# A change to a kernel

A Trainium2 kernel in Tile for eight cores. Each change is traced through the code before it is run; then its result is given, and at the end why.

## The inputs

From the reference program:

~~~python
kernel_name = 'mk_xattn_seq_d1_seqx_r2_80a393'
~~~

The reference program's inputs, by name, type and shape, before any split over the cores:

~~~text
x: bfloat16 [16, 512, 512]
ctx_1024: bfloat16 [16, 512, 512]
L0_xattn_Wq: bfloat16 [512, 512]
L0_xattn_bq: bfloat16 [512]
L0_xattn_Wk: bfloat16 [512, 512]
L0_xattn_bk: bfloat16 [512]
L0_xattn_Wv: bfloat16 [512, 512]
L0_xattn_bv: bfloat16 [512]
L0_xattn_Wo: bfloat16 [512, 512]
L0_xattn_bo: bfloat16 [512]
L0_xattn_ln1_g: bfloat16 [512]
L0_xattn_ln1_b: bfloat16 [512]
L0_xattn_W1: bfloat16 [512, 2048]
L0_xattn_b1: bfloat16 [2048]
L0_xattn_W2: bfloat16 [2048, 512]
L0_xattn_b2: bfloat16 [512]
L0_xattn_ln2_g: bfloat16 [512]
L0_xattn_ln2_b: bfloat16 [512]
~~~

## The kernel

This version passes the check below.

~~~python
from contextlib import ExitStack
import concourse.bass as bass
import concourse.tile as tile
from concourse import mybir
from concourse.libnrt import PhysicalAddress, get_dma_mask_from_physical, logical_to_physical_core_id
from concourse.masks import make_identity
BF = mybir.dt.bfloat16
F32 = mybir.dt.float32
I32 = mybir.dt.int32
AF = mybir.ActivationFunctionType
OP = mybir.AluOpType
ENG = mybir.EngineType
CORES = ("core_a", "core_b", "hbm")
SHIFT = 28.0
SCALE = 1.0 / (32.0 ** 0.5)
RL_LO = 1.7e-38
RL_HI = 1.6e32
VAR_HI = 1e30
ET_BUFS = 7
def input_shard_spec():
    return {"x": (CORES, None, None), "ctx_1024": (CORES, None, None)}
def kernel(tc, ins, outs):
    nc = tc.nc
    out = outs[0][:, :, :].rearrange("(r b) (n p) d -> r b n p d", b=2, p=128)
    x, cx = ins["x"], ins["ctx_1024"]
    W = {k: ins["L0_xattn_" + k] for k in
         ("Wq", "bq", "Wk", "bk", "Wv", "bv", "Wo", "bo", "ln1_g", "ln1_b", "W1", "b1", "W2", "b2", "ln2_g", "ln2_b")}
    with ExitStack() as es:
        P1 = es.enter_context(tc.sbuf_pool(name="const", bufs=1))
        PW = es.enter_context(tc.sbuf_pool(name="work", bufs=3))
        PD = es.enter_context(tc.psum_pool(name="ps_d", bufs=4))
        PS = es.enter_context(tc.psum_pool(name="ps_s", bufs=1))
        early = ExitStack()
        PX = early.enter_context(tc.sbuf_pool(name="early", bufs=1))
        ident = P1.tile([128, 128], BF, name="ident")
        make_identity(nc, ident[:])
        ctile = PX.tile([128, 4, 512], BF, name="ctile")
        cT = [PX.tile([128, 4, 512], BF, name=f"cT{b}") for b in range(2)]
        xT = [PX.tile([128, 4, 512], BF, name=f"xT{b}") for b in range(2)]
        xtile = [P1.tile([128, 4, 512], BF, name=f"xtile{b}") for b in range(2)]
        w = {k: (P1 if k == "Wo" else PX).tile([128, 4, 512], BF, name="w" + k) for k in ("Wq", "Wk", "Wv", "Wo")}
        w1 = P1.tile([128, 4, 2048], BF, name="w1")
        w2 = P1.tile([128, 16, 512], BF, name="w2")
        brow = P1.tile([32, 128], BF, name="brow")
        bc = {}
        def ld(t, src):
            nc.sync.dma_start(out=t[:], in_=src.rearrange("(n p) d -> p n d", p=128))
        def ldbc(k, eng):
            bc[k] = P1.tile([128, 512], BF, name="bc_" + k)
            eng.dma_start(out=bc[k][:], in_=W[k].rearrange("(o d) -> o d", o=1).broadcast_to([128, 512]))
        def ldT(dst, src):
            nc.sync.dma_start_transpose(out=dst[:], in_=src)
        def ldhalves(t, src):
            for i in range(2):
                nc.sync.dma_start(out=t[:, 2 * i:2 * i + 2, :],
                                  in_=src[256 * i:256 * i + 256].rearrange("(n p) d -> p n d", p=128))
        def ldcols(k):
            for i in range(2):
                nc.sync.dma_start(out=w[k][:, :, 256 * i:256 * i + 256],
                                  in_=W[k][:, 256 * i:256 * i + 256].rearrange("(n p) d -> p n d", p=128))
        ldhalves(ctile, cx[0])
        ldcols("Wk")
        for i, k in enumerate(("bk", "bq", "ln1_g", "ln1_b")):
            nc.scalar.dma_start(out=brow[4 * i:4 * i + 4, :], in_=W[k].rearrange("(t p) -> t p", p=128))
        nc.scalar.dma_start(out=brow[16:32, :], in_=W["b1"].rearrange("(t p) -> t p", p=128))
        ldT(xT[0], x[0])
        ldcols("Wq")
        ldbc("bv", nc.sync)
        ld(w["Wv"], W["Wv"])
        ldT(cT[1], cx[1])
        ldT(xT[1], x[1])
        ld(xtile[0], x[0])
        ldbc("bo", nc.sync)
        ld(w["Wo"], W["Wo"])
        ld(xtile[1], x[1])
        for k in ("ln1_g", "ln1_b", "b2"):
            ldbc(k, nc.sync)
        nc.sync.dma_start(out=w1[:], in_=W["W1"].rearrange("(n p) d -> p n d", p=128))
        zero = P1.tile([128, 512], BF, name="zero")
        nc.vector.memset(zero[:], 0.0)
        onec = P1.tile([128, 1], BF, name="onec")
        nc.vector.memset(onec[:], 1.0)
        nshift = P1.tile([128, 1], F32, name="nshift")
        nc.vector.memset(nshift[:], -SHIFT)
        nhalf = P1.tile([128, 1], F32, name="nhalf")
        nc.vector.memset(nhalf[:], -0.5)
        mask = P1.tile([128, 128], BF, name="mask")
        mask0 = P1.tile([128, 128], BF, name="mask0")
        nc.gpsimd.memset(mask[:], 1.0)
        nc.gpsimd.affine_select(out=mask[:], in_=mask[:], pattern=[[1, 128]], compare_op=OP.is_gt,
                                fill=0.0, base=0, channel_multiplier=-1)
        nc.gpsimd.tensor_copy(mask0[:], mask[:])
        nc.gpsimd.memset(mask0[0:1, 0:1], 1.0)
        bcol = P1.tile([128, 32], F32, name="bcol")
        BK, BQ, G1, B1L, BF1 = 0, 4, 8, 12, 16
        V, qT, kT, cN = [], [], [], []
        for b in range(2):
            V.append(PX.tile([128, 4, 16, 33], BF, name=f"V{b}"))
            nc.gpsimd.memset(V[b][:, :, :, 32:33], 1.0)
            qT.append(PX.tile([128, 4, 512], BF, name=f"qT{b}"))
            kT.append(PX.tile([128, 4, 512], BF, name=f"kT{b}"))
            cN.append(P1.tile([128, 4, 512], BF, name=f"cN{b}"))
        rls = P1.tile([128, 8, 16], F32, name="rls")
        mvs = P1.tile([128, 8, 2], F32, name="mvs")
        x1T = [P1.tile([128, 4, 512], BF, name=f"x1T{b}") for b in range(2)]
        x1 = [P1.tile([128, 4, 512], BF, name=f"x1_{b}") for b in range(2)]
        hT = P1.tile([128, 16, 512], BF, name="hT")
        bcb2 = P1.tile([128, 512], BF, name="bcb2")
        last = {}
        def acc(dt=F32):
            return PD.tile([128, 512], dt, name="d")
        def transpose_one(dst, src, n, on_act=False):
            p = acc(BF)
            for t in range(4):
                nc.tensor.transpose(p[:, 128 * t:128 * t + 128], src[:, n, 128 * t:128 * t + 128], ident[:])
            o, i = dst[:, :, 128 * n:128 * n + 128], p[:].rearrange("p (t q) -> p t q", t=4)
            if on_act:
                nc.scalar.copy(o, i)
            else:
                nc.vector.tensor_copy(o, i)
        def proj(dst, wt, src, m, bias, on_act=False, cols=slice(0, 512)):
            p = acc()
            for t in range(4):
                nc.tensor.matmul(p[:, cols], lhsT=wt[:, t, 128 * m:128 * m + 128], rhs=src[:, t, cols],
                                 start=(t == 0), stop=(t == 3))
            if on_act:
                nc.scalar.activation(dst[:, m, cols], p[:, cols], AF.Identity, bias=bcol[:, bias + m:bias + m + 1])
            else:
                nc.vector.tensor_scalar(out=dst[:, m, cols], in0=p[:, cols], scalar1=bcol[:, bias + m:bias + m + 1],
                                        scalar2=None, op0=OP.add)
        def vproj(b, cT, n):
            p = acc()
            for t in range(4):
                nc.tensor.matmul(p[:], lhsT=cT[:, t, 128 * n:128 * n + 128], rhs=w["Wv"][:, t, :],
                                 start=(t == 0), stop=(t == 3))
            nc.vector.tensor_tensor(out=V[b][:, n, :, 0:32], in0=p[:].rearrange("p (h d) -> p h d", d=32),
                                    in1=bc["bv"][:].rearrange("p (h d) -> p h d", d=32), op=OP.add)
        ets = {}
        def score_step(b, items):
            ps = PS.tile([128, 4, 512], F32, name="s")
            e = PX.tile([128, 4, 512], BF, name="et", bufs=ET_BUFS)
            N = 0
            diag = []
            for g, kb, k in items:
                q0 = max(128 * kb, 256 * k)
                w_ = 256 * k + 256 - q0
                for j in range(4):
                    r = 32 * j
                    nc.tensor.matmul(ps[:, j, N:N + w_], lhsT=kT[b][r:r + 32, g, 128 * kb:128 * kb + 128],
                                     rhs=qT[b][r:r + 32, g, q0:q0 + w_], start=True, stop=True)
                if kb >= 2 * k:
                    diag.append((kb, e[:, :, N:N + 128]))
                ets[b, g, kb, k] = (e, N - q0)
                N += w_
            nc.scalar.activation(e[:, :, 0:N], ps[:, :, 0:N], AF.Exp, bias=nshift[:], scale=SCALE)
            def masks():
                for i, (kb, d) in enumerate(diag):
                    mk = mask0 if kb == 0 else mask
                    eng = nc.gpsimd if i == len(diag) - 1 else nc.vector
                    eng.tensor_tensor(out=d, in0=d, in1=mk[:].unsqueeze(1).broadcast_to([128, 4, 128]), op=OP.mult)
            return masks
        def av_half(b, g, k):
            pc = PD.tile([128, 512], F32, name="d")
            for q in range(2):
                qb = 2 * k + q
                for h in range(4):
                    o = pc[:, 132 * q + 33 * h:132 * q + 33 * h + 33]
                    seq = [x for x in (2, 3, 1, 0) if x <= qb]
                    for i, kb in enumerate(seq):
                        e, off = ets[b, g, kb, k]
                        off += 128 * qb
                        nc.tensor.matmul(o, lhsT=e[:, h, off:off + 128], rhs=V[b][:, kb, 4 * g + h, :],
                                         start=(i == 0), stop=(i == len(seq) - 1))
            pv = pc[:, 0:264].rearrange("p (s e) -> p s e", e=33)
            rl = rls[:, 4 * b + g, 8 * k:8 * k + 8]
            nc.vector.reciprocal(rl, pv[:, :, 32])
            nc.vector.tensor_tensor(out=cN[b][:, 2 * k:2 * k + 2, 128 * g:128 * g + 128].rearrange("p q (h d) -> p q h d", d=32),
                                    in0=pv[:, :, 0:32].rearrange("p (q h) d -> p q h d", h=4),
                                    in1=rl.rearrange("p (q h) -> p q h", h=4).unsqueeze(3).broadcast_to([128, 2, 4, 32]),
                                    op=OP.mult)
            if g == 3 and k == 0:
                nc.vector.memset(cN[b][0:1, 0, :], 0.0)
        def safe_attention(b):
            for h in range(16):
                g, r = h // 4, 32 * (h % 4)
                for qb in range(4):
                    nk = 128 * qb + 128
                    ps = PD.tile([128, 512], F32, name="d")
                    nc.tensor.matmul(ps[:, 0:nk], lhsT=qT[b][r:r + 32, g, 128 * qb:128 * qb + 128],
                                     rhs=kT[b][r:r + 32, g, 0:nk], start=True, stop=True)
                    sc = PW.tile([128, 512], F32, name="s1", bufs=4)
                    nc.vector.tensor_copy(sc[:, 0:nk], ps[:, 0:nk])
                    diag = sc[:, 128 * qb:nk]
                    if qb == 0:
                        nc.gpsimd.affine_select(out=diag[:, 1:128], in_=diag[:, 1:128], pattern=[[-1, 127]], compare_op=OP.is_gt,
                                                fill=-1e30, base=-1, channel_multiplier=1)
                    else:
                        nc.gpsimd.affine_select(out=diag, in_=diag, pattern=[[-1, 128]], compare_op=OP.is_gt,
                                                fill=-1e30, base=0, channel_multiplier=1)
                    m = PW.tile([128, 1], F32, name="fm")
                    nc.vector.reduce_max(m[:], sc[:, 0:nk], axis=mybir.AxisListType.X)
                    nc.vector.tensor_scalar(out=m[:], in0=m[:], scalar1=-SCALE, scalar2=None, op0=OP.mult)
                    e = PW.tile([128, 512], BF, name="fe", bufs=2)
                    nc.scalar.activation(e[:, 0:nk], sc[:, 0:nk], AF.Exp, bias=m[:], scale=SCALE)
                    pt = PD.tile([128, 512], BF, name="d")
                    for k in range(qb + 1):
                        nc.tensor.transpose(pt[:, 128 * k:128 * k + 128], e[:, 128 * k:128 * k + 128], ident[:])
                    eT = PW.tile([128, 512], BF, name="y")
                    nc.vector.tensor_copy(eT[:, 0:nk], pt[:, 0:nk])
                    pc = PD.tile([128, 512], F32, name="d")
                    for k in range(qb + 1):
                        nc.tensor.matmul(pc[:, 0:33], lhsT=eT[:, 128 * k:128 * k + 128], rhs=V[b][:, k, h, :],
                                         start=(k == 0), stop=(k == qb))
                    fr = PW.tile([128, 1], F32, name="fr")
                    nc.vector.reciprocal(fr[:], pc[:, 32:33])
                    nc.vector.tensor_scalar(out=cN[b][:, qb, 32 * h:32 * h + 32], in0=pc[:, 0:32],
                                            scalar1=fr[:], scalar2=None, op0=OP.mult)
            nc.vector.memset(cN[b][0:1, 0, :], 0.0)
        def rstd(mv):
            rs = PW.tile([128, 1], F32, name="rs", bufs=5)
            nc.vector.tensor_scalar(out=rs[:], in0=mv[:, 1:2], scalar1=1e-5, scalar2=None, op0=OP.add)
            last[ENG.Pool] = nc.gpsimd.tensor_tensor(out=rs[:], in0=rs[:], in1=nhalf[:], op=OP.pow)
            return rs
        ctxT = [P1.tile([128, 4, 512], BF, name="ctxT")] * 2
        def o_proj(b, n):
            p = acc()
            for t in range(4):
                last[ENG.PE] = nc.tensor.matmul(p[:], lhsT=ctxT[b][:, t, 128 * n:128 * n + 128], rhs=w["Wo"][:, t, :],
                                 start=(t == 0), stop=(t == 3))
            s = PW.tile([128, 512], F32, name="s1", bufs=4)
            nc.vector.tensor_tensor(out=s[:], in0=p[:], in1=xtile[b][:, n, :], op=OP.add)
            st = PW.tile([128, 6], F32, name="st", bufs=4)
            nc.vector.bn_stats(st[:], s[:])
            mv = mvs[:, 4 * b + n, :]
            last[ENG.DVE] = nc.vector.bn_aggr(mv, st[:])
            rs = rstd(mv)
            def norm():
                nc.vector.tensor_scalar(out=cN[b][:, n, :], in0=s[:], scalar1=mv[:, 0:1], scalar2=rs[:],
                                        op0=OP.subtract, op1=OP.mult)
            return norm
        def x_norm(b, n):
            xn = cN[b][:, n, :]
            pt = acc(BF)
            for t in range(4):
                nc.tensor.transpose(pt[:, 128 * t:128 * t + 128], xn[:, 128 * t:128 * t + 128], ident[:])
            for t in range(4):
                o, i = x1T[b][:, t, 128 * n:128 * n + 128], pt[:, 128 * t:128 * t + 128]
                if t % 2 and b == 1:
                    nc.scalar.activation(o, i, AF.Identity, bias=bcol[:, B1L + t:B1L + t + 1], scale=bcol[:, G1 + t:G1 + t + 1])
                else:
                    nc.vector.tensor_scalar(out=o, in0=i, scalar1=bcol[:, G1 + t:G1 + t + 1],
                                            scalar2=bcol[:, B1L + t:B1L + t + 1], op0=OP.mult, op1=OP.add)
        def x1_op(b, n):
            xn = cN[b][:, n, :]
            nc.gpsimd.tensor_tensor(out=x1[b][:, n, :], in0=xn, in1=bc["ln1_g"][:], op=OP.mult)
            nc.gpsimd.tensor_tensor(out=x1[b][:, n, :], in0=x1[b][:, n, :], in1=bcb2[:], op=OP.add)
        def out_proj(b):
            for n in range(4):
                transpose_one(ctxT[b], cN[b], n)
            for n in range(4):
                o_proj(b, n)()
            for n in range(4):
                x_norm(b, n)
            if b == 0:
                for n in range(4):
                    x1_op(b, n)
        def ffn1(b, m, lo=0, hi=512, on_act=True):
            p = acc()
            for t in range(4):
                nc.tensor.matmul(p[:, 0:hi - lo], lhsT=w1[:, t, 128 * m:128 * m + 128], rhs=x1T[b][:, t, lo:hi],
                                 start=(t == 0), stop=(t == 3))
            if on_act:
                last[ENG.Activation] = nc.scalar.activation(hT[:, m, lo:hi], p[:, 0:hi - lo], AF.Relu,
                                                            bias=bcol[:, BF1 + m:BF1 + m + 1])
            else:
                nc.vector.tensor_scalar(out=hT[:, m, lo:hi], in0=p[:, 0:hi - lo], scalar1=bcol[:, BF1 + m:BF1 + m + 1],
                                        scalar2=0.0, op0=OP.add, op1=OP.max)
        yos = {(0, n): P1.tile([128, 512], BF, name=f"yo0{n}") for n in range(4)}
        def ffn2_mm(p, n, lo=0, hi=16):
            for m in range(lo, hi):
                nc.tensor.matmul(p, lhsT=hT[:, m, 128 * n:128 * n + 128], rhs=w2[:, m, :],
                                 start=(m == 0), stop=(m == 15))
        def ffn2_ln(b, n, p):
            s = PW.tile([128, 512], F32, name="s1", bufs=4)
            nc.vector.tensor_tensor(out=s[:], in0=p, in1=x1[b][:, n, :], op=OP.add)
            st = PW.tile([128, 6], F32, name="st", bufs=4)
            nc.vector.bn_stats(st[:], s[:])
            mv = PW.tile([128, 2], F32, name="mv")
            nc.vector.bn_aggr(mv[:], st[:])
            rs = rstd(mv)
            y = PW.tile([128, 512], F32, name="y2")
            nc.vector.scalar_tensor_tensor(out=y[:], in0=s[:], scalar=mv[:, 0:1], in1=bc["ln2_g"][:],
                                           op0=OP.subtract, op1=OP.mult)
            nc.vector.scalar_tensor_tensor(out=yos[b, n][:], in0=y[:], scalar=rs[:], in1=bc["ln2_b"][:],
                                           op0=OP.mult, op1=OP.add)
        def T0(dst, src, n, a=False):
            return lambda: transpose_one(dst, src, n, a)
        def XB(b, n):
            return lambda: nc.gpsimd.tensor_tensor(out=xtile[b][:, n, :], in0=xtile[b][:, n, :], in1=bc["bo"][:], op=OP.add)
        def K(b, m, a=False):
            return lambda: proj(kT[b], w["Wk"], cT[b], m, BK, a)
        def Q(b, m, a=False):
            return lambda: proj(qT[b], w["Wq"], xT[b], m, BQ, a)
        def Qh(b, m, k, a=False):
            return lambda: proj(qT[b], w["Wq"], xT[b], m, BQ, a, slice(256 * k, 256 * k + 256))
        def Vp(b, n):
            return lambda: vproj(b, cT[b], n)
        def AV(b, g, k):
            return lambda: av_half(b, g, k)
        def DT(b, n):
            return lambda: nc.sync.dma_start_transpose(out=ctxT[b][:, :, 128 * n:128 * n + 128], in_=cN[b][:, n, :])
        def DX(b, n):
            return lambda: nc.sync.dma_start_transpose(out=x1T[b][:, :, 128 * n:128 * n + 128], in_=cN[b][:, n, :])
        def XS(b, k):
            def f():
                for t in range(4):
                    o = x1T[b][:, t, 256 * k:256 * k + 256]
                    nc.vector.tensor_scalar(out=o, in0=o, scalar1=bcol[:, G1 + t:G1 + t + 1],
                                            scalar2=bcol[:, B1L + t:B1L + t + 1], op0=OP.mult, op1=OP.add)
            return f
        def O(b, n):
            def f():
                norms[b, n] = o_proj(b, n)
            return f
        norms = {}
        def XN(b, n):
            return lambda: norms[b, n]()
        def X1(n):
            return lambda: x1_op(0, n)
        def F(h, lo, hi, both=True):
            def f():
                for m in range(lo, hi):
                    ffn1(0, m, 256 * h, 256 * h + 256, not both or m % 2 == 1)
            return f
        def BB():
            nc.gpsimd.tensor_tensor(out=bcb2[:], in0=bc["ln1_b"][:], in1=bc["b2"][:], op=OP.add)
        def W2(i):
            return lambda: nc.sync.dma_start(out=w2[:, 4 * i:4 * i + 4, :],
                                             in_=W["W2"][512 * i:512 * i + 512].rearrange("(n p) d -> p n d", p=128))
        def LD2(k):
            return lambda: ldbc(k, nc.sync)
        slots = [
            [Q(0, 1), Vp(0, 0)], [Q(0, 2), Vp(0, 1)], [Q(0, 3), AV(0, 0, 0), Vp(0, 2)], [Vp(0, 3), AV(0, 1, 0), Qh(0, 0, 1), K(1, 0), XB(0, 0)],
            [AV(0, 2, 0), K(1, 1), AV(0, 3, 0), DT(0, 0), DT(0, 1), Qh(1, 0, 0), XB(0, 1)], [K(1, 2), Q(1, 1)],
            [K(1, 3), Q(1, 2)], [O(0, 0), O(0, 1), XN(0, 0), DX(0, 0)], [Q(1, 3), XN(0, 1), DX(0, 1), Vp(1, 0)],
            [Vp(1, 1), AV(0, 0, 1), Qh(1, 0, 1), XB(0, 2), W2(0), W2(1)], [Vp(1, 2), Vp(1, 3), XB(0, 3), XS(0, 0), W2(2), W2(3)],
            [AV(0, 1, 1), F(0, 0, 3)], [AV(0, 2, 1), AV(0, 3, 1), DT(0, 2), DT(0, 3), F(0, 3, 4), LD2("ln2_g"), LD2("ln2_b")],
            [F(0, 4, 7), AV(1, 0, 0), AV(1, 1, 0)], [O(0, 2), AV(1, 2, 0), AV(1, 3, 0), DT(1, 0), DT(1, 1), F(0, 7, 8), XB(1, 0)],
            [O(0, 3), XN(0, 2), DX(0, 2), F(0, 8, 10), XB(1, 1)],
            [F(0, 10, 12), XN(0, 3), DX(0, 3), F(0, 12, 14)], [O(1, 0), F(0, 14, 16)],
            [XS(0, 1), AV(1, 0, 1), O(1, 1), F(1, 0, 1)], [XN(1, 0), DX(1, 0), F(1, 1, 5)],
            [XN(1, 1), DX(1, 1), AV(1, 1, 1), F(1, 5, 8)],
        ]
        kv0, kv1 = [(0, 0), (1, 0)], [(2, 1), (3, 1)]
        def pack(p, q):
            return [[(0, *p), (0, *q), (1, *q)], [(1, *p), (2, *p)], [(2, *q), (3, *p), (3, *q)]]
        full = [[(g, 0, 1), (g, 1, 1)] for g in range(4)]
        h0, h1 = pack(*kv0), pack(*kv1)
        tail = [full[0], full[1], h1[0], full[2], h1[1], full[3], h1[2]]
        steps = [(0, it) for it in [[(g, *kv0[0]), (g, *kv0[1])] for g in range(4)] + tail] + [(1, it) for it in h0 + tail]
        with tc.manual_schedule(engines={ENG.PE, ENG.Pool, ENG.DVE, ENG.SP}):
            pw = PS.tile([128, 4, 512], F32, name="s")
            for _ in range(8):
                nc.tensor.matmul(pw[:, 0, :], lhsT=zero[:, 0:128], rhs=zero[:], start=True, stop=True)
            for n in range(4):
                T0(cT[0], ctile, n, n % 2 == 1)()
            pb = PD.tile([128, 512], BF, name="d")
            nc.tensor.transpose(pb[:, 0:32], brow[:], ident[0:32, 0:32])
            nc.vector.tensor_copy(bcol[:], pb[:, 0:32])
            for k in range(2):
                proj(kT[0], w["Wk"], cT[0], 0, BK, True, slice(256 * k, 256 * k + 256))
            K(0, 1, True)()
            K(0, 2)()
            Qh(0, 0, 0, True)()
            K(0, 3)()
            masks = lambda: None
            for i, fill in enumerate(slots):
                now = score_step(*steps[i])
                masks()
                masks = now
                for f in fill:
                    f()
            masks()
            F(1, 8, 10, False)()
            AV(1, 2, 1)()
            F(1, 10, 11, False)()
            AV(1, 3, 1)()
            DT(1, 2)()
            DT(1, 3)()
            XS(1, 0)()
            XB(1, 2)()
            XB(1, 3)()
            BB()
            c1 = P1.tile([128, 128], F32, name="c1")
            nc.vector.tensor_scalar(out=c1[:], in0=rls[:].rearrange("p a b -> p (a b)"), scalar1=RL_LO, scalar2=None, op0=OP.is_ge)
            cnt = P1.tile([128, 2], F32, name="cnt")
            c2 = P1.tile([128, 128], F32, name="c2")
            nc.vector.scalar_tensor_tensor(out=c2[:], in0=rls[:].rearrange("p a b -> p (a b)"), scalar=RL_HI, in1=c1[:],
                                           op0=OP.is_le, op1=OP.mult, accum_out=cnt[:, 0:1])
            F(1, 11, 16, False)()
            p2 = PS.tile([128, 4, 512], F32, name="s")
            ffn2_mm(p2[:, 0, :], 0, 0, 10)
            O(1, 2)()
            for eng, ins in last.items():
                with tc.issue_after(ins.ins):
                    tc.mark_branch_hint_location("safe", "LikelyTaken", engines=(eng,))
            O(1, 3)()
            ffn2_mm(p2[:, 0, :], 0, 10, 16)
            XN(1, 2)()
            DX(1, 2)()
            XN(1, 3)()
            DX(1, 3)()
            for n in range(4):
                X1(n)()
            c3 = P1.tile([128, 8], F32, name="c3")
            nc.vector.tensor_scalar(out=c3[:], in0=mvs[:, :, 1], scalar1=VAR_HI, scalar2=None, op0=OP.is_le)
            nc.vector.reduce_sum(cnt[:, 1:2], c3[:], axis=mybir.AxisListType.X)
            cntb = P1.tile([128, 2], BF, name="cntb")
            nc.vector.tensor_copy(cntb[:], cnt[:])
            ffn2_mm(p2[:, 1, :], 1)
            pf = PD.tile([128, 512], F32, name="d")
            nc.tensor.matmul(pf[0:1, 0:1], lhsT=cntb[:, 0:1], rhs=onec[:], start=True, stop=False)
            nc.tensor.matmul(pf[0:1, 0:1], lhsT=cntb[:, 1:2], rhs=onec[:], start=False, stop=True)
            bad = P1.tile([1, 1], I32, name="bad")
            flagged = nc.vector.tensor_scalar(out=bad[:], in0=pf[0:1, 0:1], scalar1=128 * 136 - 0.5, scalar2=None, op0=OP.is_lt)
            XS(1, 1)()
            ffn2_mm(p2[:, 2, :], 2)
            SEQS = (ENG.PE, ENG.Activation, ENG.DVE, ENG.Pool)
            flag = nc.values_load(bad[0:1, 0:1], engines=SEQS, min_val=0, max_val=1,
                                  skip_runtime_bounds_check_because="the value is the 0 or 1 of a comparison")
            ffn2_mm(p2[:, 3, :], 3)
        with tc.If(flag != 0, preferred_fallthrough_block=True, label="safe"):
            safe_attention(0)
            safe_attention(1)
            out_proj(0)
            out_proj(1)
            for m in range(16):
                ffn1(0, m)
            for n in range(4):
                ffn2_mm(p2[:, n, :], n)
        early.close()
        PR = es.enter_context(tc.sbuf_pool(name="recv", bufs=1))
        yos.update({(1, n): PR.tile([128, 512], BF, name=f"yo1{n}") for n in range(4)})
        recv = [PR.tile([128, 7, 512], BF, name=f"recv{i}") for i in range(8)]
        with tc.collective(replica_groups=[list(range(8))], shared_outs=[r[:] for r in recv], sems=8) as cc:
            def gather(sem, items, first=False, split=False):
                for arm in tc.SwitchCoreId([ENG.Pool, ENG.SP], n=512):
                    rank = arm.logical % 8
                    node = arm.node_id_4 if hasattr(arm, "node_id_4") else int(arm) // 128
                    if rank == 0:
                        if first:
                            cc.wait_entry_barrier(synchronizes=[r[:] for r in recv])
                        for b, n, c in items:
                            nc.sync.dma_start(out=out[0, b, n][:, c], in_=yos[b, n][:, c])
                        tot = 0
                        for s in range(1, 8):
                            src = logical_to_physical_core_id(arm.logical + s, node & 1, trn_type="TRN2")
                            tot += bin(get_dma_mask_from_physical(src, arm.pa.phys)).count("1")
                        if not split:
                            cc.wait_inc(cc.sems[sem], tot * len(items), acquire=[recv[4 * b + n][:, :, c] for b, n, c in items])
                        for i, (b, n, c) in enumerate(items):
                            if split:
                                cc.wait_inc(cc.sems[sem + i], tot, acquire=[recv[4 * b + n][:, :, c]])
                            nc.sync.dma_start(out=out[1:8, b, n].rearrange("r p d -> p r d")[:, :, c], in_=recv[4 * b + n][:, :, c])
                    else:
                        dst = logical_to_physical_core_id(arm.logical - rank, node & 1, trn_type="TRN2")
                        pa = PhysicalAddress.from_phys(dst)
                        mask_ = get_dma_mask_from_physical(arm.pa.phys, dst)
                        for i, (b, n, c) in enumerate(items):
                            cc.remote_dma(recv[4 * b + n][:, rank - 1, c], yos[b, n][:, c],
                                          remote_sem=cc.sems[sem + i * split],
                                          pid=pa.pnc, routing_id=pa.rid, dma_engine_mask=mask_)
            ALL, LEFT, RIGHT = slice(0, 512), slice(0, 256), slice(256, 512)
            with tc.manual_schedule(engines={ENG.Pool}):
                ffn2_ln(0, 0, p2[:, 0, :])
                ffn2_ln(0, 1, p2[:, 1, :])
                gather(0, [(0, 0, ALL), (0, 1, ALL)], True)
                for n in range(2, 4):
                    ffn2_ln(0, n, p2[:, n, :])
                    gather(n - 1, [(0, n, ALL)])
                for n in range(4):
                    x1_op(1, n)
            for m in range(16):
                ffn1(1, m)
            for n in range(2):
                p = acc()
                ffn2_mm(p[:], n)
                ffn2_ln(1, n, p[:])
                gather(3 + n, [(1, n, ALL)])
            with tc.manual_schedule(engines={ENG.DVE}):
                for n in range(2, 4):
                    s = PW.tile([128, 512], F32, name="s1", bufs=4)
                    st = PW.tile([128, 2, 6], F32, name="st2", bufs=2)
                    for i, c in enumerate((LEFT, RIGHT)):
                        p = acc()
                        for m in range(16):
                            nc.tensor.matmul(p[:, 0:256], lhsT=hT[:, m, 128 * n:128 * n + 128], rhs=w2[:, m, c],
                                             start=(m == 0), stop=(m == 15))
                        nc.vector.tensor_tensor(out=s[:, c], in0=p[:, 0:256], in1=x1[1][:, n, c], op=OP.add)
                        nc.vector.bn_stats(st[:, i, :], s[:, c])
                    mv = PW.tile([128, 2], F32, name="mv")
                    nc.vector.bn_aggr(mv[:], st[:])
                    rs = rstd(mv)
                    y = PW.tile([128, 512], F32, name="y2")
                    for c in (LEFT, RIGHT) if n == 3 else (ALL,):
                        nc.vector.scalar_tensor_tensor(out=y[:, c], in0=s[:, c], scalar=mv[:, 0:1], in1=bc["ln2_g"][:, c],
                                                       op0=OP.subtract, op1=OP.mult)
                        nc.vector.scalar_tensor_tensor(out=yos[1, n][:, c], in0=y[:, c], scalar=rs[:], in1=bc["ln2_b"][:, c],
                                                       op0=OP.mult, op1=OP.add)
                    if n == 2:
                        gather(5, [(1, 2, ALL)])
            gather(6, [(1, 3, LEFT), (1, 3, RIGHT)], split=True)
~~~

## The check

Each version is built for the chip and then run in the instruction-level simulator with its race detector on. The run must end, and the outputs must be finite and agree with the reference within bounds. A version can fail by a data race, a semaphore race, a deadlock, NaN or inf, wrong values, a read of memory that it has not written, or a refusal by the build. The simulator fills memory that was never written with NaN and refuses most reads of bytes that still belong to an earlier tile. Tile gives a tile its slot at its first write; tiles of one tag take their slots in the order in which the code first writes them, while other ready work may be reordered; a deadlock over slots is found when the kernel is built. The race detector takes semaphore waits and drains, with what follows from them, as order. Queue order serves between TensorE's matmuls and transposes, except in the row-tile case below; on another engine it does not order a compute instruction's write after an earlier compute instruction's read, whatever the distance. It also counts as data races, when nothing orders them, two engines on one PSUM bank and 32-partition quadrant, reads included; two matmuls from different row tiles of one tiling mode into one bank and quadrant; and two Pool instructions in which different Q7 cores both read or both write the same 16 partitions, the cores being counted from each operand's start partition. A wait on an engine's compute instruction covers its earlier compute instructions. Most reads of SBUF or PSUM bytes last written under another tensor's name are refused, padding included.

## Change 1, to the kernel above

~~~diff
--- before.py
+++ after.py
@@ -41,7 +41,8 @@
         w = {k: (P1 if k == "Wo" else PX).tile([128, 4, 512], BF, name="w" + k) for k in ("Wq", "Wk", "Wv", "Wo")}
         w1 = P1.tile([128, 4, 2048], BF, name="w1")
         w2 = P1.tile([128, 16, 512], BF, name="w2")
-        brow = P1.tile([32, 128], BF, name="brow")
+        bkrow = P1.tile([4, 128], BF, name="bkrow")
+        brow = P1.tile([28, 128], BF, name="brow")
         bc = {}
         def ld(t, src):
             nc.sync.dma_start(out=t[:], in_=src.rearrange("(n p) d -> p n d", p=128))
@@ -50,21 +51,20 @@
             eng.dma_start(out=bc[k][:], in_=W[k].rearrange("(o d) -> o d", o=1).broadcast_to([128, 512]))
         def ldT(dst, src):
             nc.sync.dma_start_transpose(out=dst[:], in_=src)
-        def ldhalves(t, src):
-            for i in range(2):
-                nc.sync.dma_start(out=t[:, 2 * i:2 * i + 2, :],
-                                  in_=src[256 * i:256 * i + 256].rearrange("(n p) d -> p n d", p=128))
-        def ldcols(k):
-            for i in range(2):
-                nc.sync.dma_start(out=w[k][:, :, 256 * i:256 * i + 256],
-                                  in_=W[k][:, 256 * i:256 * i + 256].rearrange("(n p) d -> p n d", p=128))
-        ldhalves(ctile, cx[0])
-        ldcols("Wk")
-        for i, k in enumerate(("bk", "bq", "ln1_g", "ln1_b")):
+        def ldcols(k, i):
+            nc.sync.dma_start(out=w[k][:, :, 256 * i:256 * i + 256],
+                              in_=W[k][:, 256 * i:256 * i + 256].rearrange("(n p) d -> p n d", p=128))
+        for i in range(2):
+            nc.sync.dma_start(out=ctile[:, 2 * i:2 * i + 2, :],
+                              in_=cx[0][256 * i:256 * i + 256].rearrange("(n p) d -> p n d", p=128))
+            ldcols("Wk", i)
+        nc.scalar.dma_start(out=bkrow[:], in_=W["bk"].rearrange("(t p) -> t p", p=128))
+        for i, k in enumerate(("bq", "ln1_g", "ln1_b")):
             nc.scalar.dma_start(out=brow[4 * i:4 * i + 4, :], in_=W[k].rearrange("(t p) -> t p", p=128))
-        nc.scalar.dma_start(out=brow[16:32, :], in_=W["b1"].rearrange("(t p) -> t p", p=128))
+        nc.scalar.dma_start(out=brow[12:28, :], in_=W["b1"].rearrange("(t p) -> t p", p=128))
         ldT(xT[0], x[0])
-        ldcols("Wq")
+        ldcols("Wq", 0)
+        ldcols("Wq", 1)
         ldbc("bv", nc.sync)
         ld(w["Wv"], W["Wv"])
         ldT(cT[1], cx[1])
@@ -91,8 +91,9 @@
                                 fill=0.0, base=0, channel_multiplier=-1)
         nc.gpsimd.tensor_copy(mask0[:], mask[:])
         nc.gpsimd.memset(mask0[0:1, 0:1], 1.0)
-        bcol = P1.tile([128, 32], F32, name="bcol")
-        BK, BQ, G1, B1L, BF1 = 0, 4, 8, 12, 16
+        bkcol = P1.tile([128, 4], F32, name="bkcol")
+        bcol = P1.tile([128, 28], F32, name="bcol")
+        BQ, G1, B1L, BF1 = 0, 4, 8, 12
         V, qT, kT, cN = [], [], [], []
         for b in range(2):
             V.append(PX.tile([128, 4, 16, 33], BF, name=f"V{b}"))
@@ -119,14 +120,15 @@
             else:
                 nc.vector.tensor_copy(o, i)
         def proj(dst, wt, src, m, bias, on_act=False, cols=slice(0, 512)):
+            bias = bias[:, m:m + 1]
             p = acc()
             for t in range(4):
                 nc.tensor.matmul(p[:, cols], lhsT=wt[:, t, 128 * m:128 * m + 128], rhs=src[:, t, cols],
                                  start=(t == 0), stop=(t == 3))
             if on_act:
-                nc.scalar.activation(dst[:, m, cols], p[:, cols], AF.Identity, bias=bcol[:, bias + m:bias + m + 1])
+                nc.scalar.activation(dst[:, m, cols], p[:, cols], AF.Identity, bias=bias)
             else:
-                nc.vector.tensor_scalar(out=dst[:, m, cols], in0=p[:, cols], scalar1=bcol[:, bias + m:bias + m + 1],
+                nc.vector.tensor_scalar(out=dst[:, m, cols], in0=p[:, cols], scalar1=bias,
                                         scalar2=None, op0=OP.add)
         def vproj(b, cT, n):
             p = acc()
@@ -205,7 +207,7 @@
                     pt = PD.tile([128, 512], BF, name="d")
                     for k in range(qb + 1):
                         nc.tensor.transpose(pt[:, 128 * k:128 * k + 128], e[:, 128 * k:128 * k + 128], ident[:])
-                    eT = PW.tile([128, 512], BF, name="y")
+                    eT = PW.tile([128, 512], BF, name="y", bufs=2)
                     nc.vector.tensor_copy(eT[:, 0:nk], pt[:, 0:nk])
                     pc = PD.tile([128, 512], F32, name="d")
                     for k in range(qb + 1):
@@ -298,11 +300,11 @@
         def XB(b, n):
             return lambda: nc.gpsimd.tensor_tensor(out=xtile[b][:, n, :], in0=xtile[b][:, n, :], in1=bc["bo"][:], op=OP.add)
         def K(b, m, a=False):
-            return lambda: proj(kT[b], w["Wk"], cT[b], m, BK, a)
+            return lambda: proj(kT[b], w["Wk"], cT[b], m, bkcol, a)
         def Q(b, m, a=False):
-            return lambda: proj(qT[b], w["Wq"], xT[b], m, BQ, a)
+            return lambda: proj(qT[b], w["Wq"], xT[b], m, bcol[:, BQ:BQ + 4], a)
         def Qh(b, m, k, a=False):
-            return lambda: proj(qT[b], w["Wq"], xT[b], m, BQ, a, slice(256 * k, 256 * k + 256))
+            return lambda: proj(qT[b], w["Wq"], xT[b], m, bcol[:, BQ:BQ + 4], a, slice(256 * k, 256 * k + 256))
         def Vp(b, n):
             return lambda: vproj(b, cT[b], n)
         def AV(b, g, k):
@@ -344,12 +346,12 @@
             [AV(0, 2, 0), K(1, 1), AV(0, 3, 0), DT(0, 0), DT(0, 1), Qh(1, 0, 0), XB(0, 1)], [K(1, 2), Q(1, 1)],
             [K(1, 3), Q(1, 2)], [O(0, 0), O(0, 1), XN(0, 0), DX(0, 0)], [Q(1, 3), XN(0, 1), DX(0, 1), Vp(1, 0)],
             [Vp(1, 1), AV(0, 0, 1), Qh(1, 0, 1), XB(0, 2), W2(0), W2(1)], [Vp(1, 2), Vp(1, 3), XB(0, 3), XS(0, 0), W2(2), W2(3)],
-            [AV(0, 1, 1), F(0, 0, 3)], [AV(0, 2, 1), AV(0, 3, 1), DT(0, 2), DT(0, 3), F(0, 3, 4), LD2("ln2_g"), LD2("ln2_b")],
+            [AV(0, 1, 1), AV(0, 2, 1), F(0, 0, 1)], [AV(0, 3, 1), DT(0, 2), DT(0, 3), F(0, 1, 4), LD2("ln2_g"), LD2("ln2_b")],
             [F(0, 4, 7), AV(1, 0, 0), AV(1, 1, 0)], [O(0, 2), AV(1, 2, 0), AV(1, 3, 0), DT(1, 0), DT(1, 1), F(0, 7, 8), XB(1, 0)],
-            [O(0, 3), XN(0, 2), DX(0, 2), F(0, 8, 10), XB(1, 1)],
+            [XN(0, 2), DX(0, 2), O(0, 3), F(0, 8, 10), XB(1, 1)],
             [F(0, 10, 12), XN(0, 3), DX(0, 3), F(0, 12, 14)], [O(1, 0), F(0, 14, 16)],
-            [XS(0, 1), AV(1, 0, 1), O(1, 1), F(1, 0, 1)], [XN(1, 0), DX(1, 0), F(1, 1, 5)],
-            [XN(1, 1), DX(1, 1), AV(1, 1, 1), F(1, 5, 8)],
+            [XS(0, 1), AV(1, 0, 1), XN(1, 0), DX(1, 0), O(1, 1), F(1, 0, 1)], [F(1, 1, 5)],
+            [F(1, 5, 7), XN(1, 1), DX(1, 1), AV(1, 1, 1), F(1, 7, 8)],
         ]
         kv0, kv1 = [(0, 0), (1, 0)], [(2, 1), (3, 1)]
         def pack(p, q):
@@ -362,17 +364,26 @@
             pw = PS.tile([128, 4, 512], F32, name="s")
             for _ in range(8):
                 nc.tensor.matmul(pw[:, 0, :], lhsT=zero[:, 0:128], rhs=zero[:], start=True, stop=True)
-            for n in range(4):
-                T0(cT[0], ctile, n, n % 2 == 1)()
-            pb = PD.tile([128, 512], BF, name="d")
-            nc.tensor.transpose(pb[:, 0:32], brow[:], ident[0:32, 0:32])
-            nc.vector.tensor_copy(bcol[:], pb[:, 0:32])
-            for k in range(2):
-                proj(kT[0], w["Wk"], cT[0], 0, BK, True, slice(256 * k, 256 * k + 256))
-            K(0, 1, True)()
+            def Kh(m, k, a=True):
+                proj(kT[0], w["Wk"], cT[0], m, bkcol, a, slice(256 * k, 256 * k + 256))
+            def bias_cols(dst, src, n):
+                pb = PD.tile([128, 512], BF, name="d")
+                nc.tensor.transpose(pb[:, 0:n], src[:], ident[0:n, 0:n])
+                nc.vector.tensor_copy(dst[:], pb[:, 0:n])
+            T0(cT[0], ctile, 0)()
+            T0(cT[0], ctile, 1)()
+            bias_cols(bkcol, bkrow, 4)
+            Kh(0, 0)
+            Kh(1, 0)
+            T0(cT[0], ctile, 2)()
+            T0(cT[0], ctile, 3)()
+            Kh(0, 1)
+            Kh(1, 1)
+            bias_cols(bcol, brow, 28)
             K(0, 2)()
+            Kh(3, 0)
             Qh(0, 0, 0, True)()
-            K(0, 3)()
+            Kh(3, 1, False)
             masks = lambda: None
             for i, fill in enumerate(slots):
                 now = score_step(*steps[i])
~~~

### Trace

1. The hunks in order.
   - `brow` [32,128] becomes `bkrow` [4,128] plus `brow` [28,128], in P1.
   - `ldhalves` goes, `ldcols` takes a half index, and the `ctile` and `Wk` halves interleave on SP. The bias rows shift by four.
   - `bcol` [128,32] becomes `bkcol` [128,4] plus `bcol` [128,28]; the offsets become BQ=0, G1=4, B1L=8, BF1=12.
   - `proj` takes an access pattern as bias.
   - `eT`, tag "y", gets bufs=2.
   - `K` passes `bkcol`; `Q` and `Qh` pass slices.
   - Slots 11, 12, 15, 18, 19 and 20 are reordered (`AV(0,2,1)`, `XN`/`DX`).
   - The prologue is rewritten with `Kh` and `bias_cols`, using tag "d" (4 PSUM slots).

2. Bias rows. `bq`, `ln1_g` and `ln1_b` go to `brow[4*i:4*i+4]` with i=0,1,2, so rows 0-3, 4-7 and 8-11. `b1` holds 2048 values, which is 16 rows of 128, at `brow[12:28]`. All 28 rows are written. `bkrow` gets four rows from `bk` (512 values). Offsets: BQ+3=3, G1+3=7, B1L+3=11, BF1+15=27. Each agrees with its rows, and 27 is the last column of `bcol`. `BK` is gone; its former users were `K` and the prologue projections, and both now pass `bkcol`.

3. `ldcols` and the loads. The calls are `ldcols("Wk", i)` for i=0,1, then `("Wq",0)` and `("Wq",1)`. Each writes `w[k][:, :, 256i:256i+256]`, so both halves of both weights are loaded. `ctile` gets n=0,1 and then n=2,3. No call of `ldhalves` remains. These loads write disjoint ranges and carry no transpose; Tile orders each reader behind its own load.

4. `bias_cols(bkcol, bkrow, 4)`. The transpose reads `bkrow[:]` ([4,128], starting at partition 0) with `ident[0:4,0:4]` and writes `pb[:,0:4]`, 128 partitions by 4 bf16. Does an operand rule bite? The Trainium skill's PSUM page says a 2-byte transpose writes slots in aligned pairs; the counts 4 and 28 are even, the start is 0 and the step is 1, so every element lands at its own address. The copy reads exactly `pb[:,0:n]`, all of it written, and writes fp32 to SBUF. `ident[0:28,0:28]` matches the 28 rows of `brow`. The bank belongs to `pb` alone while it lives, so no other row tile shares it.

5. Is `bkcol` or `bcol` read before its write? Program order: T0 0, T0 1, `bkcol`, Kh(0,0), Kh(1,0), T0 2, T0 3, Kh(0,1), Kh(1,1), `bcol`, K(0,2), Kh(3,0), Qh(0,0,0), Kh(3,1). Every `K*` follows `bkcol`, and the first reader of `bcol`, Qh, follows its copy. The ACT readers wait on the DVE copy through Tile's dependency. `bias[:, m:m + 1]` on `bcol[:, BQ:BQ + 4]` slices an access pattern, giving [128,1] at column m; on `bkcol` it slices the tile directly.

6. Is `kT[0]` complete? m=0 and m=1 get columns 0-255 from Kh(.,0) and 256-511 from Kh(.,1); m=2 is written whole; m=3 gets its halves from ACT and DVE, in disjoint columns and separate PSUM tiles. Kh(0,0) and Kh(1,0) read `cT[0]` columns 0-255, written by T0 0 and T0 1. `Wk` columns for m=0,1 lie in half 0 and for m=2,3 in half 1; both are loaded. Step 0 scores keys 0-255 against queries 0-255 of group 0: Kh(0,0) and Qh(0,0,0) supply them.

7. Could the four "d" slots lock? The first writes run T0 0, T0 1, bk, Kh00, Kh10, T0 2, T0 3, Kh01, Kh11, bcol, and so on. Kh10 waits for T0 0's copy, T0 2 for T0 1's copy, T0 3 for the `bkcol` copy, Kh01 for Kh00's ACT evacuation. Each awaited evacuation depends only on earlier PE work and, for Kh00's, on the earlier `bkcol` copy on DVE, and DVE's manual order is the same program order. No backward wait appears.

8. `AV(0,2,1)` now in slot 11. It needs `ets[0,2,kb,1]` for kb 0..3. Steps 4-10 are full0, full1, h1[0], full2, h1[1], full3, h1[2]. kb 0,1 come from step 7, kb 2 from h1[1] at step 8, kb 3 from h1[2] at step 10. Step 10's masks run inside iteration 11, after `score_step` 11 and before the fills, so the multiplication precedes this read. Slots of "et": step 11 reuses step 4's, last read by AV(0,0,1) in slot 9; step 12 reuses step 5's (full1), read by AV(0,1,1) in slot 11; step 14 reuses step 7's (full2), now released in slot 11, earlier than before; step 15 reuses step 8's, whose groups 1 and 2 are both finished in slot 11; step 16 reuses step 9's, freed by AV(0,3,1) in slot 12. No cycle.

9. `DT(0,2)` and `DT(0,3)` read `cN[0][:,2..3,:]`, whose four 128-column groups come from AV(0,0..3,1). AV(0,3,1) stands just before them in slot 12. Complete.

10. Moved norms. XN(0,2) opens slot 15; `norms[0,2]` was set by O(0,2) in slot 14. XN(1,0) in slot 18 follows O(1,0) in slot 17. XN(1,1) in slot 20 follows O(1,1) in slot 18. Tag "s1" has 4 slots and "rs" 5; between O(0,2) and O(1,1) each tile is consumed sooner or within one further allocation, so neither runs out.

11. Does XN(1,0) overwrite `cN[1]` too early? It writes block n=0, whose un-normalised reader DT(1,0) was issued in slot 14 and had to finish before O(1,0) could use `ctxT`. AV(1,0,1), placed just before, writes blocks 2-3 only. DX(1,0) writes `x1T[1]` columns 0-127, read next by XS(1,0) after the loop, which follows DX(1,1) too. Does F(1,...) touch it? `F` calls `ffn1(0, ...)`, reading `x1T[0]`, columns 256-511, scaled by XS(0,1) at the head of slot 18.

12. F coverage for h=0: 0-1, 1-4, 4-7, 7-8, 8-10, 10-12, 12-14, 14-16. For h=1: 0-1, 1-5, 5-7, 7-8, then 8-16 after the loop. Every `hT` chunk is written once. F(0,0,1) still follows XS(0,0) of slot 10.

13. `eT` with bufs=2: tag "y" has no other user (`y2` is separate). Its reader is the following matmul group, so two slots rotate. Space per partition: +256 for `bkrow`, +32 for `bkcol`, -1024 here. The total falls.

14. Weighing. No fault was found. The riskiest new access is `AV(0,2,1)` reading step 10's masked exponentials in slot 11; `masks()` running before `for f in fill` closes it. The early XN(1,0) is closed by O(1,0)'s dependence on DT(1,0). The small transposes remain a slight doubt about builder checks. The forecast is that the version passes.

Verdict before the run: it passes the check (chance of passing: 90 in 100).

### Result

The version passed the check.

## Why change 1 passed

A near version read memory that it had not written, or went out of bounds:

~~~text
concourse.bass_interp.WorkerFailure: Worker process crashed during simulation: 1 (exit code 1), 2 (exit code 1), 3 (exit code 1), 4 (exit code 1), 5 (exit code 1), 6 (exit code 1), 7 (exit code 1), 8 (exit code 1)
Worker 1 raised RuntimeError: Attempt to read data for sbuf tensor bcol_171 (id: 32) accessed memory that's uninitialized
(The other workers' errors are in this exception's `raised`, and on stderr.)
~~~

From that version to this one (the hunks that bear on the fault; 5 others are left out):

~~~diff
--- before.py
+++ after.py
@@ -90,6 +92,7 @@
         nc.gpsimd.tensor_copy(mask0[:], mask[:])
         nc.gpsimd.memset(mask0[0:1, 0:1], 1.0)
-        bcol = P1.tile([128, 32], F32, name="bcol")
-        BK, BQ, G1, B1L, BF1 = 0, 4, 8, 12, 16
+        bkcol = P1.tile([128, 4], F32, name="bkcol")
+        bcol = P1.tile([128, 28], F32, name="bcol")
+        BQ, G1, B1L, BF1 = 0, 4, 8, 12
         V, qT, kT, cN = [], [], [], []
         for b in range(2):
@@ -123,7 +127,7 @@
                                  start=(t == 0), stop=(t == 3))
             if on_act:
-                nc.scalar.activation(dst[:, m, cols], p[:, cols], AF.Identity, bias=bcol[:, bias + m:bias + m + 1])
+                nc.scalar.activation(dst[:, m, cols], p[:, cols], AF.Identity, bias=bias)
             else:
-                nc.vector.tensor_scalar(out=dst[:, m, cols], in0=p[:, cols], scalar1=bcol[:, bias + m:bias + m + 1],
+                nc.vector.tensor_scalar(out=dst[:, m, cols], in0=p[:, cols], scalar1=bias,
                                         scalar2=None, op0=OP.add)
         def vproj(b, cT, n):
@@ -362,16 +366,19 @@
                 nc.tensor.matmul(pw[:, 0, :], lhsT=zero[:, 0:128], rhs=zero[:], start=True, stop=True)
             def Kh(m, k, a=True):
-                proj(kT[0], w["Wk"], cT[0], m, BK, a, slice(256 * k, 256 * k + 256))
+                proj(kT[0], w["Wk"], cT[0], m, bkcol, a, slice(256 * k, 256 * k + 256))
+            def bias_cols(dst, src, n):
+                pb = PD.tile([128, 512], BF, name="d")
+                nc.tensor.transpose(pb[:, 0:n], src[:], ident[0:n, 0:n])
+                nc.vector.tensor_copy(dst[:], pb[:, 0:n])
             T0(cT[0], ctile, 0)()
             T0(cT[0], ctile, 1)()
+            bias_cols(bkcol, bkrow, 4)
             Kh(0, 0)
             Kh(1, 0)
             T0(cT[0], ctile, 2)()
             T0(cT[0], ctile, 3)()
-            pb = PD.tile([128, 512], BF, name="d")
-            nc.tensor.transpose(pb[:, 0:32], brow[:], ident[0:32, 0:32])
-            nc.vector.tensor_copy(bcol[:], pb[:, 0:32])
             Kh(0, 1)
             Kh(1, 1)
+            bias_cols(bcol, brow, 28)
             K(0, 2)()
             Kh(3, 0)
~~~

The likeliest break was the K bias of the first projections. `Kh(0, 0)` and `Kh(1, 0)` were moved ahead of the last two `ctile` transposes, and their activations read `bias` on ScalarE. Here `bias_cols(bkcol, bkrow, 4)` stands before both, so the copy into `bkcol` is traced before either read and Tile makes each read depend on it. `bcol` is filled by `bias_cols(bcol, brow, 28)` ahead of its first reader, `Qh(0, 0, 0, True)()`.

The near version had already moved the two calls, but passed `BK`, so `proj` read `bcol[:, bias + m:bias + m + 1]`. Its only write, `nc.vector.tensor_copy(bcol[:], pb[:, 0:32])`, came later, after `T0(cT[0], ctile, 3)()`. A read traced before the write has no producer to wait for. The message names `bcol_171` as uninitialized; the activation of `Kh(0, 0)` is likely the reader, since the message gives no instruction.

The deciding rule, that most reads of never-written bytes are refused, comes from the check and the message; that the dependency follows traced order comes from the code's order and Tile's access tracking. What the near version would compute on a chip is not run.

The trace in hindsight. Step 5 decided it: it lists the prologue in program order and places every K projection after `bkcol` and the first `Qh` after `bcol`. The slot arithmetic recounts: with 7 "et" buffers step 11 takes step 4's slot, kb 2 and kb 3 of group 2 come from steps 8 and 10, and `Kh(1, 0)` takes the "d" slot of the first `T0`. Step 14's doubt, that small transposes might meet builder checks, is settled by the pass for the 4-row and 28-row operands.

To carry over. When projections are moved earlier in a prologue, check that the tile holding their bias column is written above the first moved call; splitting that tile needs every row offset and reader recounted.
